# A change to a kernel

A Trainium2 kernel in raw Bass. Each change is traced through the code before it is run; then its result is given, and at the end why.

## The inputs

The reference program's inputs, by name, type and shape:

~~~text
x: float32 [4, 1024, 256]
ctx_768: float32 [4, 77, 192]
mask_BxS2_bk0: bool [4, 77]
L0_xattn_ln_x_g: float32 [192]
L0_xattn_ln_x_b: float32 [192]
L0_xattn_ln_l_g: float32 [256]
L0_xattn_ln_l_b: float32 [256]
L0_xattn_qn_g: float32 [64]
L0_xattn_kn_g: float32 [64]
L0_xattn_Wq: float32 [256, 256]
L0_xattn_Wkv: float32 [512, 192]
L0_xattn_Wlkv: float32 [512, 256]
L0_xattn_Wo: float32 [256, 256]
L0_xattn_bo: float32 [256]
L0_ffn_gate_w: float32 [64, 256]
L0_ffn_gate_bias: float32 [64]
L0_ffn_w_gate: float32 [64, 256, 128]
L0_ffn_w_up: float32 [64, 256, 128]
L0_ffn_w_down: float32 [64, 128, 256]
~~~

## The kernel

This version passes the check below. Parts that the changes do not touch are left out, as marked.

~~~python
from contextlib import ExitStack
import numpy as np
import concourse.bass as bass
from concourse import mybir
F32 = mybir.dt.float32
F32R = mybir.dt.float32r
BF16 = mybir.dt.bfloat16
U32 = mybir.dt.uint32
I32 = mybir.dt.int32
U8 = mybir.dt.uint8
ALU = mybir.AluOpType
ACT = mybir.ActivationFunctionType
AX = mybir.AxisListType
P = 128
B, S, D = 4, 1024, 256
NCTX, DCTX = 77, 192
H, DH = 4, 64
PR = H // 2
TPB = S // P
QT = 4
QW = QT * P
NKT = TPB + 1
NCP = NCTX + 1
NK = S + NCP
VW = DH + 1
VP = 3 * DH
NSC = 3
E, TOPK, G, TG, CAP = 64, 8, 8, 4, 256
EG = E // G
I = 128
ROUTE_SCALE = 2.5
NTOK = B * S
DUMP = CAP
ROW = D + 1 + E
LN_EPS = 1e-5
RMS_EPS = 1e-8
BIG = 1e30
MAGIC = 0x5F3759DF
SIDE = 3
RING = 8
JOIN_PARTS = 8
W_FREE = (16, 22, 39)
W_BUFS = W_FREE[-1]
NPR = 3
KEY_PAIRS = (NKT + 1) // 2
def key_order(b):
    return (0, 1, 2, 3, 4, 5, 6, 7, TPB) if b == 0 else (4, 5, 6, 7, 0, 1, 2, 3, TPB)
COST = {"z": {"act": 0.6}, "ln_turn": {"pe": 0.25, "act": 0.95}, "qk": {"pe": 1.75, "act": 1.2},
# ... lines 49 to 55 left out
        "group_ids": {"dve": 0.9}, "mask_groups": {"dve": 1.2}, "bar_groups": {"dve": 0.9}, "best": {"dve": 0.9},
        "replace": {"dve": 1.2}, "chosen": {"dve": 0.8}, "count": {"dve": 0.8}, "pos": {"pe": 0.6, "dve": 0.9},
        "slots": {"dve": 1.5}, "slot_ids": {"dve": 0.4}, "weights": {"dve": 1.2}, "scale_weights": {"dve": 1.0},
        "scat": {"pool": 1.3}, "scale": {"dve": 1.3}, "lag": {}}
SCORES, VALUES, COPIES = {"pe": 0.95, "act": 1.2}, {"pe": 1.75}, {"act": 2.4}
SLOT = 2.4
STATS_PIECES = 9
CHOICE = ("gates", "group_sums", "groups", "group_ids", "mask_groups", "bar_groups", "best", "replace", "chosen",
          "count", "pos", "slots", "slot_ids", "weights", "scale_weights")
FILLS = 4
HALF_SCATTERS = 16 * QT * TOPK
PHASE = 2 * NKT * PR
KEY_PACE = 4
ROOM = 1
START = -60
class Plan:
    def __init__(self):
        self.tasks, self.units, self.steps, self.blocks = [], [], [], []
        self.slots, self.load, self.at, self.newest = {}, {}, {}, {}
        order = [(b, x, pr) for b in range(B) for x in range(2) for pr in range(PR)]
        n_slots = PHASE * 2 * B
        for g in range(n_slots):
            self.fill(g, SCORES if g % 2 == 0 else VALUES)
            if g % (2 * NKT) == 2 * NKT - 1:
                self.fill(g, COPIES)
        self.keys(0, START, START, 3)
        self.maxima((0, 0, 0), START, -3)
        for n, blk in enumerate(order[1:]):
            self.scales(order[n], 2 * NKT * (n + 1))
        self.put(("residual", 0, 0), 0)
        for b in range(B):
            a = 2 * PHASE * b
            for n, blk in enumerate([(b, 0, 1), (b, 1, 0), (b, 1, 1)]):
                self.maxima(blk, a + 2 * NKT * n, a + 2 * NKT * (n + 1) - 4)
            if b + 1 < B:
                self.stats(b + 1, a - 10 if b else a)
                self.keys(b + 1, a, a + PHASE, KEY_PACE)
                self.maxima((b + 1, 0, 0), a + PHASE + 2 * NKT, a + 2 * PHASE - 4)
            for x in range(2):
                if (b, x) != (0, 0):
                    self.route((b, 0) if x else (b - 1, 1), a + PHASE * x + 4)
        for g in range(START, 0):
            for t in self.slots.get(g, ()):
                self.add(*t)
        self.add("scores", *order[0], 0)
        for g in range(n_slots):
            n, kt = g // 2, g // 2 % NKT
            if g % 2 == 0 and n + 1 < NKT * len(order):
                self.add("scores", *order[(n + 1) // NKT], (n + 1) % NKT)
            if g % 2:
                self.add("values", *order[n // NKT], kt)
            for t in self.slots.get(g, ()):
                self.add(*t)
            if g % 2 and kt == NKT - 1:
                self.add("o_copy", *order[n // NKT])
        for q in range(QT):
            self.add("scale", *order[-1], q)
        for g in sorted(self.slots):
            if g >= n_slots:
                for t in self.slots[g]:
                    self.add(*t)
        for t in self.route_tasks(B - 1, 1, parts=[(q, q + 1) for q in range(QT)]):
            self.add(*t)
            if t[0] == "scale_weights":
                for k in range(TOPK):
                    self.add("scat", B - 1, 1, t[3], k)
    def fill(self, g, cost):
        for e, c in cost.items():
            at = g
            while c > 0:
                have = self.load.get((e, at), 0.0)
                part = min(c, max(SLOT - have, 0.0))
                self.load[(e, at)] = have + part
                c -= part
                at += 1
    def put(self, t, first, after=(), room=ROOM):
        first = max([first, self.newest.get(t[0], first)] + [self.at[k] + hop for k, hop in after])
        cost = COST[t[0]]
        def over(g):
            return max([0.0] + [self.load.get((e, g), 0.0) + c - SLOT for e, c in cost.items()])
        g = min(range(first, first + room + 1), key=over)
        self.slots.setdefault(g, []).append(t)
        for e, c in cost.items():
            self.load[(e, g)] = self.load.get((e, g), 0.0) + c
        self.at[t] = self.newest[t[0]] = g
        return g
    def chain(self, tasks, first, after=(), pace=0):
        for n, t in enumerate(tasks):
            self.put(t, first + int(pace * n), after)
            after = [(t, 0 if n + 1 < len(tasks) and set(COST[tasks[n + 1][0]]) == set(COST[t[0]]) else 1)]
        return after
    def scales(self, blk, first):
        self.chain([("scale", *blk, q) for q in range(QT)], first + 1, pace=1)
    def stats(self, b, first):
        self.put(("x_next", b), first, [(("z", b - 1, TPB), 1)])
        self.chain([("stats", b, n) for n in range(STATS_PIECES)], first, [(("x_next", b), 4)])
    def keys(self, b, first, free, pace):
        begin = max(first, self.at[("stats", b, STATS_PIECES - 1)] + 1 if b else first)
        for pair in range(KEY_PAIRS):
            tiles = key_order(b)[2 * pair:2 * pair + 2]
            for j in tiles:
                n = key_order(b).index(j)
                self.put(("z", b, j), begin + int(pace * n), [(("v", b, key_order(b)[n - 2]), 1)] if n >= 2 else [])
                self.put(("ln_turn", b, j), first, [(("z", b, j), 1)])
                read = [(("lo", b, pair - 2), 1), (("ql", b, pair - 2), 1)] if pair >= 2 else []
                self.put(("qk", b, j), first, [(("ln_turn", b, j), 1)] + read)
                self.put(("v", b, j), first, [(("qk", b, j), 1)])
            after = self.chain([("rs", b, pair, n) for n in range(4)], first, [(("v", b, tiles[-1]), 1)])
            after = self.chain([("norm", b, pair)] + ([("norm_q", b, pair)] if pair < KEY_PAIRS - 1 else []), first, after)
            turned = [(("k_turn", b, key_order(b)[2 * pair - 1]), 1), (("ql", b, pair - 1), 1)] if pair else []
            self.put(("hi", b, pair), first, after + turned)
            self.put(("lo", b, pair), first, [(("hi", b, pair), 1)])
            if pair < KEY_PAIRS - 1:
                late = free if tiles[0] < QT else first
                self.put(("ql", b, pair), late, [(("lo", b, pair), 0)])
                for j in tiles:
                    self.put(("q_turn", b, j), late, [(("hi", b, pair), 1)])
            for j in tiles:
                self.put(("k_turn", b, j), first, [(("lo", b, pair), 1)])
        self.put(("kv_done", b), first, [(("k_turn", b, TPB), 1), (("ql", b, KEY_PAIRS - 2), 0)])
    def maxima(self, blk, first, due):
        b, x, pr = blk
        halves = (0, 1) if b == 0 else (1, 0)
        tasks = [("max", b, x, pr, t, half) for half in halves for t in range(QT)]
        tasks += [("max_ctx", b, x, 2 * pr), ("max_ctx", b, x, 2 * pr + 1)]
        if first > 0:
            first = max(first, self.at[("kv_done", b)] + 1)
        pace = max(due - 3 - first, 0) / len(tasks)
        after = [(("neg", *self.last_blk), 1)] if first > 0 else []
        for n, t in enumerate(tasks):
            made = [(("k_turn", b, QT * t[5] + QT - 1 if t[0] == "max" else TPB), 1), (("q_turn", b, QT * x + QT - 1), 1)]
            self.put(t, first + int(pace * n), after + made, 1)
        self.put(("neg", *blk), first, [(tasks[-1], 1), (tasks[-3], 1)], 0)
        self.put(("qb", *blk), first, [(("neg", *blk), 1), (("ql", b, KEY_PAIRS - 2), 1)], 0)
        self.last_blk = blk
    def route(self, half, first):
        b, x = half
        tasks = self.route_tasks(b, x)
        after = self.chain(tasks, first, [(("scale", b, x, PR - 1, QT - 1), 1)])
        for q in range(QT):
            for k in range(TOPK):
                self.put(("scat", b, x, q, k), self.at[tasks[-1]] + 1 + q * TOPK + k, after, 2)
    def add(self, kind, *args):
        if kind in ("ln_turn", "qk", "v", "q_turn", "k_turn", "max_ctx", "proj", "hn_turn", "logits", "pos"):
            self.units.append((kind, *args))
        if kind in ("max", "qb"):
            self.units += [(kind, *args, i) for i in range(2)]
        if kind == "scores":
            self.steps.append(args)
            if args[3] == 0:
                self.blocks.append(args[:3])
        self.tasks.append((kind, *args))
    def route_tasks(self, b, x, parts=((0, QT),)):
        out = [("proj", b, x, t) for t in range(QT)]
        out += [("store", b, x)] + [("hn_scale", b, x, n) for n in range(4)]
        out += [("hn", b, x, t) for t in range(QT)]
        if (b, x) != (B - 1, 1):
            out.append(("residual", b, 1) if x == 0 else ("residual", b + 1, 0))
        for t in range(QT):
            out.append(("hn_turn", b, x, t))
            if t:
                out.append(("logits", b, x, t - 1))
        out.append(("logits", b, x, QT - 1))
        for part in parts:
            out += [(kind, b, x, *part) for kind in CHOICE]
        return out
def build(nc, a, out):
    with ExitStack() as ctx:
        def sem(name):
            return ctx.enter_context(nc.semaphore(name))
        slot_rows = nc.dram_tensor("slot_rows", [E * CAP, ROW], F32).ap()
        odd_sum = nc.dram_tensor("odd_sum", [NTOK + DUMP, D], F32).ap()
        names = ["x_loaded", "ctx_loaded", "wqkv_in", "wkvx_in", "qk_g_in", "misc_in", "mask_loaded", "mask_made",
                 "const_made", "empty_made", "pads_made", "filled", "vec_step", "pool_step", "stats_done", "z_made", "unit_full",
                 "emptied_act", "emptied_vec", "squares_summed", "rs_made", "normed", "hi_made", "lo_made", "ql_made",
                 "kb_copied0", "kb_copied1", "neg_made", "scores_full", "probs_made", "values_done",
                 "o_copied", "o_scaled", "xres_loaded", "xres_based", "x2_stored", "hn_scaled", "hn_made", "sel_made",
                 "slots_made", "rows_made", "scattered0", "scattered1",
                 *[f"w_early{n}" for n in range(3)], *[f"w_loaded{n}" for n in range(W_BUFS)],
                 *[f"x_in{n}" for n in range(RING)], "rows_turned", "turned_copied", "gate_up", "silu_made", "h_made",
                 "y_full", "y_made", "added0", "added1", "joined"]
        program(nc, a, out, slot_rows, odd_sum, {n: sem(n) for n in names}, ctx)
def rsqrt(v, link, x, shifted, y, t, pieces=range(4)):
    if 0 in pieces:
        link(v.tensor_scalar(shifted, x.bitcast(U32), 1, None, ALU.logical_shift_right))
        link(v.tensor_scalar(y.bitcast(I32), shifted, -1.0, float(MAGIC), ALU.mult, ALU.add))
    for n in pieces:
        if n > 0:
            link(v.scalar_tensor_tensor(t, y, -0.5, y, ALU.mult, ALU.mult))
            link(v.tensor_tensor(t, t, x, ALU.mult))
            link(v.scalar_tensor_tensor(y, t, 1.5, y, ALU.add, ALU.mult))
def layernorm_stats(v, link, s, m, b, piece):
    eps_v, scale, scale2, half, shifted = (m[n] for n in ("st_v", "ln_s", "st_r", "st_t", "st_i"))
# ... lines 249 to 280 left out
def program(nc, a, out, slot_rows, odd_sum, s, ctx):
    def sb(name, shape, dt=F32):
        return ctx.enter_context(nc.sbuf_tensor(name, shape, dt))
    with ExitStack() as first:
        def sb_first(name, shape, dt=F32):
            return first.enter_context(nc.sbuf_tensor(name, shape, dt))
        pool_mem = sb_first("pool", [P, PR * NKT * VP + TPB * D + 4 * 2 * D])
        K = [sb_first("K0", [P, H, NK], F32R), sb_first("K1", [P, H, NK], F32R)]
# ... lines 289 to 292 left out
        probs = sb_first("probs", [P, NPR, 2, QW])
        oT = sb_first("oT", [P, PR, QW])
# ... lines 295 to 297 left out
        Kb = sb_first("Kb", [VW, H, NK], F32R)
        qbT = [sb_first("qbT0", [VW, 2, QW], F32R), sb_first("qbT1", [VW, 2, QW], F32R)]
# ... lines 300 to 323 left out
    V = [pool_mem[:, 0:x_at].rearrange("p (g t d) -> p g t d", g=PR, t=NKT), V1[:]]
    den = sb("den", [P, QW])
# ... lines 326 to 343 left out
    bnC, mvC = sb("bnC", [P, QT, 6]), sb("mvC", [P, QT, 2])
    c_v, c_y, c_t, c_nb = (sb(n, [P, QT]) for n in ("c_v", "c_y", "c_t", "c_nb"))
    c_i = sb("c_i", [P, QT], U32)
# ... lines 347 to 361 left out
    ps_s = ctx.enter_context(nc.psum_tensor("ps_s", [P, NSC, QW], F32))
    ps_o = ctx.enter_context(nc.psum_tensor("ps_o", [P, 2, QW], F32))
    ps_u = ctx.enter_context(nc.psum_tensor("ps_u", [P, SIDE, 512], F32))
    m = locals()
    def parts(t, count, size):
        return [t[:, size * n:size * (n + 1)] for n in range(count)]
    w_at = parts(pool_2, 8, 3 * D) + parts(K0_2, 5, 3 * D) + parts(Q1a_2, 2, 3 * D) + parts(QL1a_2, 1, 3 * D)
# ... lines 369 to 380 left out
    plan = Plan()
    units, steps, blocks = plan.units, plan.steps, plan.blocks
    unit_no = {u: i for i, u in enumerate(units)}
    step_no = {u: i for i, u in enumerate(steps)}
    block_no = {u: i for i, u in enumerate(blocks)}
    logit_units = [u for u in units if u[0] == "logits"]
    turn_units = [u for u in units if u[0] == "hn_turn"]
    pos_units = [u for u in units if u[0] == "pos"]
    part_no = {(*u[1:3], q): n for n, u in enumerate(pos_units) for q in range(u[3], u[4])}
    def owner(u):
        return "vec" if u[0] in ("max", "max_ctx", "proj", "pos") else "act"
# ... lines 392 to 394 left out
    def bank(u):
        return ps_u[:, unit_no[u] % SIDE, :]
    def wait_full(eng, u):
        eng.wait_ge(s["unit_full"], unit_no[u] + 1)
    def wait_empty(eng, u):
        eng.wait_ge(s["emptied_" + owner(u)], emptied[unit_no[u]])
    def wait_block(eng, blk):
        eng.wait_ge(s["values_done"], NKT * (block_no[blk] + 1))
    def rows_of(j):
        return P if j < TPB else NCTX
    def queries(b, x):
        return (Q0, QL0) if x == 0 else (Q1[b % 2], QL1[b % 2])
    quarters = st[:].rearrange("p c a (g e) d -> p (c a g) (e d)", e=2).rearrange("p k (f d) -> p k f d", f=4)
    def raw_pairs(at):
        return raw[:, at % 2].rearrange("p c a (g e) d -> p (c a g) e d", e=2)
    def made(b, j, each=NKT, of=1):
        return each * b + key_order(b).index(j) // of
    def of_tiles(pair):
        return slice(0, 4 * PR) if pair < KEY_PAIRS - 1 else slice(2 * PR, 3 * PR)
    def ql_count(at):
        return (KEY_PAIRS - 1) * (at // KEY_PAIRS) + min(at % KEY_PAIRS + 1, KEY_PAIRS - 1)
    def keys_of(pair):
        return slice(2 * PR, of_tiles(pair).stop)
    def norms(r, at, pair):
        flat = r[:, at % 2].rearrange("p c a h -> p (c a h)")
        return flat if pair < KEY_PAIRS - 1 else flat[:, 2 * H:3 * H]
# ... lines 421 to 423 left out
    with ExitStack() as inner, nc.Block() as block:
        inner.enter_context(nc.allow_non_contiguous_dma(reason="small constants"))
        @block.sync
        def _(sp):
            def fill_slots(half):
                mine = slice(half * E // 2, (half + 1) * E // 2)
                sp.dma_start(slot_rows.rearrange("(e p t) r -> p e (t r)", p=P, t=2)[:, mine, :],
                             empty.rearrange("p t r -> p (t r)").unsqueeze(1).to_broadcast([P, E // 2, 2 * ROW])
                             ).then_inc(s["filled"], 16)
            def copy_kb(b, pr):
                for h in range(2 * pr, 2 * pr + 2):
                    high = slice(0, DH) if h % 2 == 0 else slice(DH, 2 * DH)
                    sp.dma_start(Kb[0:DH, h, 0:NK].bitcast(F32), K[b % 2][high, h, :].bitcast(F32)
                                 ).then_inc(s[f"kb_copied{pr}"], 16)
            sp.dma_start(xin, x_dram[0]).then_inc(s["x_loaded"], 16)
            sp.dma_start(xctx[:], a["ctx"][0]).then_inc(s["ctx_loaded"], 16)
            for dst, src in ((ln_g, a["ln_g"]), (ln_b, a["ln_b"]), (wqkv, a["wqkv"])):
                sp.dma_start(dst[:], src).then_inc(s["wqkv_in"], 16)
            sp.dma_start(qk_g[:], a["qk_g"].to_broadcast([P, 2 * DH])).then_inc(s["qk_g_in"], 16)
            for dst, src in ((lx_g, a["lx_g"]), (lx_b, a["lx_b"]), (wkvx, a["wkvx"])):
                sp.dma_start(dst[:], src).then_inc(s["wkvx_in"], 16)
            sp.dma_start(mask_u8[:], a["mask_col"].rearrange("b n o -> n (b o)")).then_inc(s["mask_loaded"], 16)
            sp.dma_start(mask_row8[:], a["mask_row"].rearrange("b o n -> o b n")).then_inc(s["mask_loaded"], 16)
# ... lines 447 to 452 left out
            for t in plan.tasks:
# ... lines 454 to 459 left out
                    copy_kb(b, 0)
                    if b == 0:
                        copy_kb(0, 1)
                elif kind == "o_copy" and t[2:] == (1, 1):
                    b = t[1]
                    if b + 1 < B:
                        wait_block(sp, t[1:])
                        copy_kb(b + 1, 1)
                    if b == B - 2:
                        sp.wait_ge(s["z_made"], NKT * B)
                        sp.wait_ge(s["lo_made"], KEY_PAIRS * B)
                        sp.wait_ge(s["ql_made"], (KEY_PAIRS - 1) * B)
                        for e in range(W_FREE[0]):
                            sp.dma_start(w_at[e], a["wexp"][e]).then_inc(s["w_early0"], 16)
                elif kind == "o_copy" and t[1:] == (B - 1, 0, PR - 1):
                    wait_block(sp, t[1:])
                    sp.wait_ge(s["squares_summed"], NKT * B)
                    for e in range(W_FREE[0], W_FREE[1]):
                        sp.dma_start(w_at[e], a["wexp"][e]).then_inc(s["w_early1"], 16)
                elif kind == "store":
                    b, x = t[1:]
                    wait_empty(sp, ("proj", b, x, QT - 1))
                    sp.dma_start(out_dram[b][:, QT * x:QT * x + QT, :], xres[:]).then_inc(s["x2_stored"], 16)
                elif kind == "residual":
# ... lines 484 to 504 left out
            def load_rows(e):
                sp.dma_start(xr[e % RING], slots_dram[e]).then_inc(s[f"x_in{e % RING}"], 16)
# ... lines 507 to 520 left out
            def link(ins):
                nonlocal n_pool
                n_pool += 1
                ins.then_inc(s["pool_step"], 1)
                pool.wait_ge(s["pool_step"], n_pool)
# ... lines 526 to 547 left out
            def scatter(b, x, q, k):
                n = part_no[(b, x, q)]
                if k == 0:
                    pool.wait_ge(s["slots_made"], n + 1)
                    pool.wait_ge(s["rows_made"], n + 1)
                    pool.wait_ge(s["hn_made"], QT * (2 * b + x) + q + 1)
                    pool.wait_ge(s["filled"], 16 * FILLS)
                pool.indirect_dma_start(
                    out=slot_rows, out_offset=bass.IndirectOffsetOnAxis(ap=slot_idx[x][:, q, k:k + 1], axis=0),
                    in_=rows[x][:, q, :], in_offset=None, bounds_check=E * CAP - 1,
                    oob_is_err=False).then_inc(s[f"scattered{x}"], 16)
# ... lines 559 to 631 left out
        def _(pe):
            def free_bank(u):
                if unit_no[u] >= SIDE:
                    wait_empty(pe, units[unit_no[u] - SIDE])
            pe.wait_ge(s["const_made"], 1)
            for t in plan.tasks:
# ... lines 638 to 707 left out
                elif kind == "qb":
                    b, x, pr = t[1:]
                    pe.wait_ge(s["neg_made"], 2 * PR * b + PR * x + pr + 1)
                    pe.wait_ge(s["ql_made"], (KEY_PAIRS - 1) * (b + 1))
                    for hh in range(2):
# ... lines 713 to 715 left out
                                             queries(b, x)[1][:, 2 * pr + hh, tile, :].bitcast(F32), ident[:])
                        i.then_inc(s["unit_full"], 1)
                elif kind == "scores":
                    b, x, pr, kt = t[1:]
                    n = step_no[t[1:]]
                    rk = rows_of(kt)
                    if kt == 0:
                        wait_empty(pe, ("qb", b, x, pr, 1))
                        if x == 0:
                            pe.wait_ge(s[f"kb_copied{pr}"], 32 * (b + 1))
                            if b == 0:
                                pe.wait_ge(s["pads_made"], 2)
                    for hh in range(2):
                        h, u = 2 * pr + hh, 2 * n + hh
                        dst = ps_s[0:rk, u % NSC, :]
                        if u >= NSC:
                            pe.wait_ge(s["probs_made"], u - NSC + 1)
                        pe.matmul(dst, K[b % 2][:, h, kt * P:kt * P + rk], queries(b, x)[0][:, h, :], start=True,
                                  stop=False)
                        pe.matmul(dst, Kb[:, h, kt * P:kt * P + rk], qbT[block_no[(b, x, pr)] % 2][:, hh, :],
                                  start=False, stop=True).then_inc(s["scores_full"], 1)
                elif kind == "values":
                    b, x, pr, kt = t[1:]
                    n = step_no[t[1:]]
                    rk = rows_of(kt)
                    if kt == 0:
                        if n == 0:
                            pe.wait_ge(s["pads_made"], 4)
                        else:
                            pe.wait_ge(s["o_copied"], block_no[(b, x, pr)])
                    for hh in range(2):
                        pe.wait_ge(s["probs_made"], 2 * n + hh + 1)
                        i = pe.matmul(ps_o[:, hh, :], V[b % 2][0:rk, pr, kt, DH * hh:DH * hh + P],
                                      probs[0:rk, n % NPR, hh, :], start=(kt == 0), stop=(kt == NKT - 1))
                    i.then_inc(s["values_done"], 1)
                elif kind == "proj":
                    b, x, tile = t[1:]
                    pe.wait_ge(s["o_scaled"], QT * block_no[(b, x, PR - 1)] + tile + 1)
                    if (b, x, tile) == (0, 0, 0):
                        pe.wait_ge(s["misc_in"], 16 * 4)
# ... lines 756 to 785 left out
            def turn(e):
                pe.wait_ge(s[f"x_in{e % RING}"], 16 * (e // RING + 1))
                if e >= 2:
                    pe.wait_ge(s["turned_copied"], e - 1)
                for k in range(2):
                    for t in range(2):
                        i = pe.transpose(ps_x[:, e % 2, k, t * P:(t + 1) * P], xr[e % RING][:, t, k * P:(k + 1) * P],
                                         ident[:])
                i.then_inc(s["rows_turned"], 1)
# ... lines 795 to 809 left out
            def down(e):
                pe.wait_ge(s["h_made"], e + 1)
                if e >= 2:
                    pe.wait_ge(s["y_made"], e - 1)
                for t in range(2):
                    i = pe.matmul(ps_y[:, e % 2, t, :], hid[e % 2][:, t * P:(t + 1) * P],
                                  w_at[e % W_BUFS][:, 4 * I:4 * I + D], start=True, stop=True)
                i.then_inc(s["y_full"], 1)
# ... lines 818 to 827 left out
        def _(act):
            for t in plan.tasks:
# ... lines 830 to 891 left out
                elif kind == "q_turn":
# ... lines 893 to 895 left out
                    if b and j == 0:
                        wait_block(act, (b - 1, 0, PR - 1))
                    act.activation(dst[:, :, at * P:(at + 1) * P], bank(t).rearrange("p (h q) -> p h q", h=H), ACT.Copy
                                   ).then_inc(s["emptied_act"], 1)
# ... lines 900 to 905 left out
                elif kind == "qb":
                    b, x, pr = t[1:]
                    n = block_no[(b, x, pr)]
                    if n >= 2:
                        wait_block(act, blocks[n - 2])
                    for hh in range(2):
                        wait_full(act, (*t, hh))
                        act.activation(qbT[n % 2][:, hh, :], bank((*t, hh))[0:VW, :], ACT.Copy
                                       ).then_inc(s["emptied_act"], 1)
                elif kind == "scores":
                    b, x, pr, kt = t[1:]
                    n = step_no[t[1:]]
                    if n >= NPR:
                        act.wait_ge(s["values_done"], n - NPR + 1)
                    if b == 0 and kt == TPB:
                        act.wait_ge(s["mask_made"], 1)
                    rk = rows_of(kt)
                    for hh in range(2):
                        u = 2 * n + hh
                        act.wait_ge(s["scores_full"], u + 1)
                        if kt < TPB:
                            act.activation(probs[:, n % NPR, hh, :], ps_s[:, u % NSC, :], ACT.Exp
                                           ).then_inc(s["probs_made"], 1)
                        else:
                            act.activation(probs[0:rk, n % NPR, hh, :], ps_s[0:rk, u % NSC, :], ACT.Exp,
                                           bias=mask_bias[:, b:b + 1]).then_inc(s["probs_made"], 1)
                elif kind == "o_copy":
                    b, x, pr = t[1:]
                    n = block_no[t[1:]]
                    wait_block(act, t[1:])
                    if pr == 0 and n:
                        wait_full(act, ("proj", *blocks[n - 1][:2], QT - 1))
                    if n:
                        act.wait_ge(s["o_scaled"], QT * n)
                    for hh in range(2):
                        mine, other = slice(DH * hh, DH * (hh + 1)), slice(DH * (1 - hh), DH * (2 - hh))
                        act.activation(oT[mine, pr, :], ps_o[mine, hh, :], ACT.Copy)
                        i = act.activation(den[mine, :], ps_o[other, hh, :], ACT.Copy)
                    i.then_inc(s["o_copied"], 1)
                elif kind == "hn":
                    b, x, tile = t[1:]
                    if tile == 0:
                        act.wait_ge(s["hn_scaled"], 2 * b + x + 1)
                        if b == 0:
                            act.wait_ge(s["filled"], 16 * FILLS)
                        else:
                            act.wait_ge(s[f"scattered{x}"], HALF_SCATTERS * b)
                    act.activation(rows[x][:, tile, 0:D], xres[:, tile, :], ACT.Identity,
                                   scale=c_y[:, tile:tile + 1], bias=c_nb[:, tile:tile + 1]).then_inc(s["hn_made"], 1)
                elif kind == "hn_turn":
                    n = turn_units.index(t)
                    if n >= 2:
                        wait_full(act, logit_units[n - 2])
                    act.activation(hnT[:, n % 2, :, :], bank(t)[:, 0:2 * P].rearrange("p (c q) -> p c q", c=2),
                                   ACT.Copy).then_inc(s["emptied_act"], 1)
                elif kind == "logits":
                    b, x, tile = t[1:]
# ... lines 963 to 966 left out
            def copy(e):
                act.wait_ge(s["rows_turned"], e + 1)
                if e >= 2:
                    act.wait_ge(s["gate_up"], e - 1)
                act.activation(xT[e % 2], ps_x[:, e % 2, :, :], ACT.Copy).then_inc(s["turned_copied"], 1)
            def gate_of(e):
                act.wait_ge(s["gate_up"], e + 1)
                if e >= 2:
                    act.wait_ge(s["h_made"], e - 1)
                act.activation(silu[e % 2], ps_g[:, e % 2, 0, :], ACT.Silu).then_inc(s["silu_made"], 1)
# ... lines 977 to 984 left out
        def _(v):
            n_vec = 0
            def link(ins):
                nonlocal n_vec
                n_vec += 1
                ins.then_inc(s["vec_step"], 1)
                v.wait_ge(s["vec_step"], n_vec)
# ... lines 992 to 1007 left out
            for t in plan.tasks:
# ... lines 1009 to 1048 left out
                elif kind == "neg":
# ... lines 1050 to 1053 left out
                    v.tensor_scalar(queries(b, x)[1][:, 2 * pr:2 * pr + 2, :, DH:VW], mx[:].unsqueeze(3), -1.0, None,
                                    ALU.mult).then_inc(s["neg_made"], 1)
                elif kind == "scale":
                    b, x, pr, tile = t[1:]
                    mine = slice(P * tile, P * (tile + 1))
                    v.wait_ge(s["o_copied"], block_no[t[1:4]] + 1)
                    link(v.reciprocal(den[:, mine], den[:, mine]))
                    v.tensor_tensor(oT[:, pr, mine], oT[:, pr, mine], den[:, mine], ALU.mult
                                    ).then_inc(s["o_scaled"], 1)
# ... lines 1063 to 1068 left out
                    link(v.bn_stats(bnC[:, tile, :], xres[:, tile, :]))
                    link(v.bn_aggr(mvC[:, tile, :], bnC[:, tile, :]))
                elif kind == "hn_scale":
                    b, x, piece = t[1:]
                    if piece == 0:
                        if 2 * b + x:
                            v.wait_ge(s["hn_made"], QT * (2 * b + x))
                        link(v.tensor_scalar(c_v[:], mvC[:, :, 1], LN_EPS, None, ALU.add))
                    rsqrt(v, link, c_v[:], c_i[:], c_y[:], c_t[:], (piece,))
                    if piece == 3:
                        v.scalar_tensor_tensor(c_nb[:], mvC[:, :, 0], -1.0, c_y[:], ALU.mult, ALU.mult
                                               ).then_inc(s["hn_scaled"], 1)
                elif kind == "gates":
                    n_part += 1
                    wait_empty(v, ("logits", b, x, tiles.stop - 1))
                    link(v.tensor_scalar(sc_, th[:, tiles, :], 1.0, 0.5, ALU.add, ALU.mult))
                    link(v.tensor_tensor(sfc_, sc_, gate_bias[:].unsqueeze(1).to_broadcast([P, n_tiles, E]), ALU.add))
# ... lines 1086 to 1175 left out
            def hidden(e):
                v.wait_ge(s["silu_made"], e + 1)
                if e >= 2:
                    v.wait_ge(s["y_full"], e - 1)
                v.tensor_tensor(hid[e % 2], silu[e % 2], ps_g[:, e % 2, 1, :], ALU.mult).then_inc(s["h_made"], 1)
            def weigh(e):
                r = e % RING
                v.wait_ge(s["y_full"], e + 1)
                if e >= RING:
                    v.wait_ge(s[f"added{e % 2}"], 32 * ((e - RING) // 2 + 1))
                for t in range(2):
                    v.tensor_scalar(y_out[r][:, t, :], ps_y[:, e % 2, t, :], xr[r][:, t, D + 1 + e:D + 2 + e], None, ALU.mult)
                v.tensor_copy(row_ids[:, r, :].unsqueeze(2), xr[r][:, :, D:D + 1]).then_inc(s["y_made"], 1)
# ... lines 1189 to 1193 left out
def kernel(x, ctx_768, mask_BxS2_bk0, L0_xattn_ln_x_g, L0_xattn_ln_x_b, L0_xattn_ln_l_g, L0_xattn_ln_l_b,
# ... lines 1195 to 1198 left out
    def chunks(wt, rows):
        return wt.reshape(-1, rows, wt.shape[-1]).transpose(1, 0, 2)
# ... lines 1201 to 1224 left out
    for name, value in data.items():
        arrays[f"in_{name}"] = np.ascontiguousarray(value)
        aps[name] = nc.dram_tensor(f"in_{name}", value.shape, mybir.dt.from_np(value.dtype),
                                   kind="ExternalInput").ap()
    out = nc.dram_tensor("out_rows", (NTOK + DUMP, D), F32, kind="ExternalOutput").ap()
# ... lines 1230 to 1233 left out
~~~

## The check

Each version is built for the chip and then run in the instruction-level simulator with its race detector on. The run must end, and the outputs must be finite and agree with the reference within bounds. A version can fail by a data race, a semaphore race, a deadlock, NaN or inf, wrong values, a read of memory that it has not written, or a refusal by the build. The simulator fills memory that was never written with NaN and refuses most reads of bytes that still belong to an earlier tile.

## Change 1, to the kernel above

~~~diff
--- before.py
+++ after.py
@@ -56,7 +56,7 @@
         "group_ids": {"dve": 0.9}, "mask_groups": {"dve": 1.2}, "bar_groups": {"dve": 0.9}, "best": {"dve": 0.9},
         "replace": {"dve": 1.2}, "chosen": {"dve": 0.8}, "count": {"dve": 0.8}, "pos": {"pe": 0.6, "dve": 0.9},
         "slots": {"dve": 1.5}, "slot_ids": {"dve": 0.4}, "weights": {"dve": 1.2}, "scale_weights": {"dve": 1.0},
-        "scat": {"pool": 1.3}, "scale": {"dve": 1.3}, "lag": {}}
+        "scat": {"pool": 1.2}, "scale": {"dve": 1.3}, "lag": {}}
 SCORES, VALUES, COPIES = {"pe": 0.95, "act": 1.2}, {"pe": 1.75}, {"act": 2.4}
 SLOT = 2.4
 STATS_PIECES = 9
@@ -68,20 +68,32 @@
 KEY_PACE = 4
 ROOM = 1
 START = -60
+HALVES = ((0, QT // 2), (QT // 2, QT))
+LAST = (B - 1, 1, PR - 1)
+def passes_of(blk):
+    return HALVES if blk == LAST else ((0, QT),)
 class Plan:
     def __init__(self):
-        self.tasks, self.units, self.steps, self.blocks = [], [], [], []
-        self.slots, self.load, self.at, self.newest = {}, {}, {}, {}
+        self.tasks, self.units, self.steps, self.blocks, self.passes = [], [], [], [], []
+        self.slots, self.load, self.at, self.newest, self.routed = {}, {}, {}, {}, []
         order = [(b, x, pr) for b in range(B) for x in range(2) for pr in range(PR)]
         n_slots = PHASE * 2 * B
+        last = n_slots - 2 * NKT
         for g in range(n_slots):
-            self.fill(g, SCORES if g % 2 == 0 else VALUES)
+            if g < last:
+                self.fill(g, SCORES if g % 2 == 0 else VALUES)
+            else:
+                self.fill(g, {e: (SCORES.get(e, 0.0) + VALUES.get(e, 0.0)) / 2 for e in ("pe", "act")})
             if g % (2 * NKT) == 2 * NKT - 1:
                 self.fill(g, COPIES)
+        steps = [(*blk, kt, *part) for blk in order for part in passes_of(blk) for kt in range(NKT)]
+        value_slot = [2 * n + 1 if 2 * n + 1 < last else last + n - last // 2 for n in range(len(steps))]
         self.keys(0, START, START, 3)
         self.maxima((0, 0, 0), START, -3)
-        for n, blk in enumerate(order[1:]):
-            self.scales(order[n], 2 * NKT * (n + 1))
+        for n, blk in enumerate(order[:-1]):
+            self.scales(blk, 2 * NKT * (n + 1), 0, QT)
+        for n, part in enumerate(HALVES):
+            self.scales(LAST, last + NKT * (n + 1), *part)
         self.put(("residual", 0, 0), 0)
         for b in range(B):
             a = 2 * PHASE * b
@@ -94,31 +106,28 @@
             for x in range(2):
                 if (b, x) != (0, 0):
                     self.route((b, 0) if x else (b - 1, 1), a + PHASE * x + 4)
+        for n, part in enumerate(HALVES):
+            self.route((B - 1, 1), last + NKT * (n + 1), *part)
         for g in range(START, 0):
             for t in self.slots.get(g, ()):
                 self.add(*t)
-        self.add("scores", *order[0], 0)
+        self.add("scores", *steps[0])
+        n = 0
         for g in range(n_slots):
-            n, kt = g // 2, g // 2 % NKT
-            if g % 2 == 0 and n + 1 < NKT * len(order):
-                self.add("scores", *order[(n + 1) // NKT], (n + 1) % NKT)
-            if g % 2:
-                self.add("values", *order[n // NKT], kt)
+            if (g % 2 == 0 or g >= last) and n + 1 < len(steps):
+                self.add("scores", *steps[n + 1])
+            done = value_slot[n] == g
+            if done:
+                self.add("values", *steps[n])
+                n += 1
             for t in self.slots.get(g, ()):
                 self.add(*t)
-            if g % 2 and kt == NKT - 1:
-                self.add("o_copy", *order[n // NKT])
-        for q in range(QT):
-            self.add("scale", *order[-1], q)
+            if done and steps[n - 1][3] == NKT - 1:
+                self.add("o_copy", *steps[n - 1][:3], *steps[n - 1][4:])
         for g in sorted(self.slots):
             if g >= n_slots:
                 for t in self.slots[g]:
                     self.add(*t)
-        for t in self.route_tasks(B - 1, 1, parts=[(q, q + 1) for q in range(QT)]):
-            self.add(*t)
-            if t[0] == "scale_weights":
-                for k in range(TOPK):
-                    self.add("scat", B - 1, 1, t[3], k)
     def fill(self, g, cost):
         for e, c in cost.items():
             at = g
@@ -144,8 +153,8 @@
             self.put(t, first + int(pace * n), after)
             after = [(t, 0 if n + 1 < len(tasks) and set(COST[tasks[n + 1][0]]) == set(COST[t[0]]) else 1)]
         return after
-    def scales(self, blk, first):
-        self.chain([("scale", *blk, q) for q in range(QT)], first + 1, pace=1)
+    def scales(self, blk, first, q0, q1):
+        self.chain([("scale", *blk, q) for q in range(q0, q1)], first + 1, pace=1)
     def stats(self, b, first):
         self.put(("x_next", b), first, [(("z", b - 1, TPB), 1)])
         self.chain([("stats", b, n) for n in range(STATS_PIECES)], first, [(("x_next", b), 4)])
@@ -188,13 +197,18 @@
         self.put(("neg", *blk), first, [(tasks[-1], 1), (tasks[-3], 1)], 0)
         self.put(("qb", *blk), first, [(("neg", *blk), 1), (("ql", b, KEY_PAIRS - 2), 1)], 0)
         self.last_blk = blk
-    def route(self, half, first):
+    def route(self, half, first, t0=0, t1=QT):
         b, x = half
-        tasks = self.route_tasks(b, x)
-        after = self.chain(tasks, first, [(("scale", b, x, PR - 1, QT - 1), 1)])
-        for q in range(QT):
-            for k in range(TOPK):
-                self.put(("scat", b, x, q, k), self.at[tasks[-1]] + 1 + q * TOPK + k, after, 2)
+        parts = [(t, t + 1) for t in range(t0, t1)] if t0 else [(t0, t1)]
+        after = self.chain(self.route_tasks(b, x, t0, t1), first, [(("scale", b, x, PR - 1, t1 - 1), 1)])
+        for part in parts:
+            tasks = [(kind, b, x, *part) for kind in CHOICE]
+            self.routed = self.chain(tasks, first, after + self.routed)
+            for q in range(*part):
+                for k in range(TOPK):
+                    n = (q - part[0]) * TOPK + k
+                    wait = n // 2 if (b, x) >= (B - 2, 1) else n
+                    self.put(("scat", b, x, q, k), self.at[tasks[-1]] + 1 + wait, self.routed, 2)
     def add(self, kind, *args):
         if kind in ("ln_turn", "qk", "v", "q_turn", "k_turn", "max_ctx", "proj", "hn_turn", "logits", "pos"):
             self.units.append((kind, *args))
@@ -203,22 +217,24 @@
         if kind == "scores":
             self.steps.append(args)
             if args[3] == 0:
-                self.blocks.append(args[:3])
+                self.passes.append(args[:3] + args[4:])
+                if args[4] == 0:
+                    self.blocks.append(args[:3])
         self.tasks.append((kind, *args))
-    def route_tasks(self, b, x, parts=((0, QT),)):
-        out = [("proj", b, x, t) for t in range(QT)]
-        out += [("store", b, x)] + [("hn_scale", b, x, n) for n in range(4)]
-        out += [("hn", b, x, t) for t in range(QT)]
+    def route_tasks(self, b, x, t0, t1):
+        tiles = range(t0, t1)
+        out = [("proj", b, x, t) for t in tiles]
+        if t1 == QT:
+            out.append(("store", b, x))
+        out += [("hn_scale", b, x, n, t0, t1) for n in range(4)]
+        out += [("hn", b, x, t) for t in tiles]
         if (b, x) != (B - 1, 1):
             out.append(("residual", b, 1) if x == 0 else ("residual", b + 1, 0))
-        for t in range(QT):
+        for t in tiles:
             out.append(("hn_turn", b, x, t))
-            if t:
+            if t > t0:
                 out.append(("logits", b, x, t - 1))
-        out.append(("logits", b, x, QT - 1))
-        for part in parts:
-            out += [(kind, b, x, *part) for kind in CHOICE]
-        return out
+        return out + [("logits", b, x, t1 - 1)]
 def build(nc, a, out):
     with ExitStack() as ctx:
         def sem(name):
@@ -383,6 +399,7 @@
     unit_no = {u: i for i, u in enumerate(units)}
     step_no = {u: i for i, u in enumerate(steps)}
     block_no = {u: i for i, u in enumerate(blocks)}
+    pass_no = {u: i for i, u in enumerate(plan.passes)}
     logit_units = [u for u in units if u[0] == "logits"]
     turn_units = [u for u in units if u[0] == "hn_turn"]
     pos_units = [u for u in units if u[0] == "pos"]
@@ -398,8 +415,10 @@
         eng.wait_ge(s["unit_full"], unit_no[u] + 1)
     def wait_empty(eng, u):
         eng.wait_ge(s["emptied_" + owner(u)], emptied[unit_no[u]])
+    def wait_pass(eng, blk, q0, q1):
+        eng.wait_ge(s["values_done"], NKT * (pass_no[(*blk, q0, q1)] + 1))
     def wait_block(eng, blk):
-        eng.wait_ge(s["values_done"], NKT * (block_no[blk] + 1))
+        wait_pass(eng, blk, *passes_of(blk)[-1])
     def rows_of(j):
         return P if j < TPB else NCTX
     def queries(b, x):
@@ -460,10 +479,10 @@
                     copy_kb(b, 0)
                     if b == 0:
                         copy_kb(0, 1)
-                elif kind == "o_copy" and t[2:] == (1, 1):
+                elif kind == "o_copy" and t[2:4] == (1, 1):
                     b = t[1]
                     if b + 1 < B:
-                        wait_block(sp, t[1:])
+                        wait_block(sp, t[1:4])
                         copy_kb(b + 1, 1)
                     if b == B - 2:
                         sp.wait_ge(s["z_made"], NKT * B)
@@ -471,8 +490,8 @@
                         sp.wait_ge(s["ql_made"], (KEY_PAIRS - 1) * B)
                         for e in range(W_FREE[0]):
                             sp.dma_start(w_at[e], a["wexp"][e]).then_inc(s["w_early0"], 16)
-                elif kind == "o_copy" and t[1:] == (B - 1, 0, PR - 1):
-                    wait_block(sp, t[1:])
+                elif kind == "o_copy" and t[1:4] == (B - 1, 0, PR - 1):
+                    wait_block(sp, t[1:4])
                     sp.wait_ge(s["squares_summed"], NKT * B)
                     for e in range(W_FREE[0], W_FREE[1]):
                         sp.dma_start(w_at[e], a["wexp"][e]).then_inc(s["w_early1"], 16)
@@ -716,9 +735,9 @@
                                              queries(b, x)[1][:, 2 * pr + hh, tile, :].bitcast(F32), ident[:])
                         i.then_inc(s["unit_full"], 1)
                 elif kind == "scores":
-                    b, x, pr, kt = t[1:]
+                    b, x, pr, kt, q0, q1 = t[1:]
                     n = step_no[t[1:]]
-                    rk = rows_of(kt)
+                    rk, mine = rows_of(kt), slice(P * q0, P * q1)
                     if kt == 0:
                         wait_empty(pe, ("qb", b, x, pr, 1))
                         if x == 0:
@@ -727,26 +746,26 @@
                                 pe.wait_ge(s["pads_made"], 2)
                     for hh in range(2):
                         h, u = 2 * pr + hh, 2 * n + hh
-                        dst = ps_s[0:rk, u % NSC, :]
+                        dst = ps_s[0:rk, u % NSC, mine]
                         if u >= NSC:
                             pe.wait_ge(s["probs_made"], u - NSC + 1)
-                        pe.matmul(dst, K[b % 2][:, h, kt * P:kt * P + rk], queries(b, x)[0][:, h, :], start=True,
+                        pe.matmul(dst, K[b % 2][:, h, kt * P:kt * P + rk], queries(b, x)[0][:, h, mine], start=True,
                                   stop=False)
-                        pe.matmul(dst, Kb[:, h, kt * P:kt * P + rk], qbT[block_no[(b, x, pr)] % 2][:, hh, :],
+                        pe.matmul(dst, Kb[:, h, kt * P:kt * P + rk], qbT[block_no[(b, x, pr)] % 2][:, hh, mine],
                                   start=False, stop=True).then_inc(s["scores_full"], 1)
                 elif kind == "values":
-                    b, x, pr, kt = t[1:]
+                    b, x, pr, kt, q0, q1 = t[1:]
                     n = step_no[t[1:]]
-                    rk = rows_of(kt)
+                    rk, mine = rows_of(kt), slice(P * q0, P * q1)
                     if kt == 0:
                         if n == 0:
                             pe.wait_ge(s["pads_made"], 4)
                         else:
-                            pe.wait_ge(s["o_copied"], block_no[(b, x, pr)])
+                            pe.wait_ge(s["o_copied"], pass_no[(b, x, pr, q0, q1)])
                     for hh in range(2):
                         pe.wait_ge(s["probs_made"], 2 * n + hh + 1)
-                        i = pe.matmul(ps_o[:, hh, :], V[b % 2][0:rk, pr, kt, DH * hh:DH * hh + P],
-                                      probs[0:rk, n % NPR, hh, :], start=(kt == 0), stop=(kt == NKT - 1))
+                        i = pe.matmul(ps_o[:, hh, mine], V[b % 2][0:rk, pr, kt, DH * hh:DH * hh + P],
+                                      probs[0:rk, n % NPR, hh, mine], start=(kt == 0), stop=(kt == NKT - 1))
                     i.then_inc(s["values_done"], 1)
                 elif kind == "proj":
                     b, x, tile = t[1:]
@@ -913,8 +932,8 @@
                         act.activation(qbT[n % 2][:, hh, :], bank((*t, hh))[0:VW, :], ACT.Copy
                                        ).then_inc(s["emptied_act"], 1)
                 elif kind == "scores":
-                    b, x, pr, kt = t[1:]
-                    n = step_no[t[1:]]
+                    b, x, pr, kt, q0, q1 = t[1:]
+                    n, mine = step_no[t[1:]], slice(P * q0, P * q1)
                     if n >= NPR:
                         act.wait_ge(s["values_done"], n - NPR + 1)
                     if b == 0 and kt == TPB:
@@ -924,28 +943,30 @@
                         u = 2 * n + hh
                         act.wait_ge(s["scores_full"], u + 1)
                         if kt < TPB:
-                            act.activation(probs[:, n % NPR, hh, :], ps_s[:, u % NSC, :], ACT.Exp
+                            act.activation(probs[:, n % NPR, hh, mine], ps_s[:, u % NSC, mine], ACT.Exp
                                            ).then_inc(s["probs_made"], 1)
                         else:
-                            act.activation(probs[0:rk, n % NPR, hh, :], ps_s[0:rk, u % NSC, :], ACT.Exp,
+                            act.activation(probs[0:rk, n % NPR, hh, mine], ps_s[0:rk, u % NSC, mine], ACT.Exp,
                                            bias=mask_bias[:, b:b + 1]).then_inc(s["probs_made"], 1)
                 elif kind == "o_copy":
-                    b, x, pr = t[1:]
-                    n = block_no[t[1:]]
-                    wait_block(act, t[1:])
+                    b, x, pr, q0, q1 = t[1:]
+                    n, mine = block_no[t[1:4]], slice(P * q0, P * q1)
+                    wait_pass(act, t[1:4], q0, q1)
                     if pr == 0 and n:
                         wait_full(act, ("proj", *blocks[n - 1][:2], QT - 1))
                     if n:
                         act.wait_ge(s["o_scaled"], QT * n)
                     for hh in range(2):
-                        mine, other = slice(DH * hh, DH * (hh + 1)), slice(DH * (1 - hh), DH * (2 - hh))
-                        act.activation(oT[mine, pr, :], ps_o[mine, hh, :], ACT.Copy)
-                        i = act.activation(den[mine, :], ps_o[other, hh, :], ACT.Copy)
+                        own, other = slice(DH * hh, DH * (hh + 1)), slice(DH * (1 - hh), DH * (2 - hh))
+                        act.activation(oT[own, pr, mine], ps_o[own, hh, mine], ACT.Copy)
+                        i = act.activation(den[own, mine], ps_o[other, hh, mine], ACT.Copy)
                     i.then_inc(s["o_copied"], 1)
                 elif kind == "hn":
                     b, x, tile = t[1:]
+                    part = [q0 for q0, q1 in passes_of((b, x, PR - 1))]
+                    if tile in part:
+                        act.wait_ge(s["hn_scaled"], 2 * b + x + 1 + part.index(tile))
                     if tile == 0:
-                        act.wait_ge(s["hn_scaled"], 2 * b + x + 1)
                         if b == 0:
                             act.wait_ge(s["filled"], 16 * FILLS)
                         else:
@@ -1056,7 +1077,9 @@
                 elif kind == "scale":
                     b, x, pr, tile = t[1:]
                     mine = slice(P * tile, P * (tile + 1))
-                    v.wait_ge(s["o_copied"], block_no[t[1:4]] + 1)
+                    its_pass = [k for k in passes_of(t[1:4])
+                                if k[0] <= tile < k[1]]
+                    v.wait_ge(s["o_copied"], pass_no[(*t[1:4], *its_pass[0])] + 1)
                     link(v.reciprocal(den[:, mine], den[:, mine]))
                     v.tensor_tensor(oT[:, pr, mine], oT[:, pr, mine], den[:, mine], ALU.mult
                                     ).then_inc(s["o_scaled"], 1)
@@ -1069,14 +1092,14 @@
                     link(v.bn_stats(bnC[:, tile, :], xres[:, tile, :]))
                     link(v.bn_aggr(mvC[:, tile, :], bnC[:, tile, :]))
                 elif kind == "hn_scale":
-                    b, x, piece = t[1:]
+                    b, x, piece, t0, t1 = t[1:]
                     if piece == 0:
-                        if 2 * b + x:
+                        if 2 * b + x and t0 == 0:
                             v.wait_ge(s["hn_made"], QT * (2 * b + x))
-                        link(v.tensor_scalar(c_v[:], mvC[:, :, 1], LN_EPS, None, ALU.add))
-                    rsqrt(v, link, c_v[:], c_i[:], c_y[:], c_t[:], (piece,))
+                        link(v.tensor_scalar(c_v[:, t0:t1], mvC[:, t0:t1, 1], LN_EPS, None, ALU.add))
+                    rsqrt(v, link, c_v[:, t0:t1], c_i[:, t0:t1], c_y[:, t0:t1], c_t[:, t0:t1], (piece,))
                     if piece == 3:
-                        v.scalar_tensor_tensor(c_nb[:], mvC[:, :, 0], -1.0, c_y[:], ALU.mult, ALU.mult
+                        v.scalar_tensor_tensor(c_nb[:, t0:t1], mvC[:, t0:t1, 0], -1.0, c_y[:, t0:t1], ALU.mult, ALU.mult
                                                ).then_inc(s["hn_scaled"], 1)
                 elif kind == "gates":
                     n_part += 1
~~~

### Trace

1. Hunks in order.
 - `COST`: `scat` 1.3 to 1.2; planner weight only.
 - `HALVES`, `LAST`, `passes_of`: the last block (3,1,1) becomes two query passes, tiles 0-1 and 2-3.
 - `Plan.__init__`: new `steps`, `value_slot`, `passes`, `routed`; the last 18 slots hold one value step each and, but for the very last slot, one score step; the hand-made tail goes.
 - `scales`, `route`, `route_tasks`, `add`: tile ranges; choice parts (0,2), (2,3), (3,4) for half (3,1); choices chained through `self.routed`.
 - `pass_no`, `wait_pass`, `wait_block`: `values_done` counted by pass.
 - SP: `t[2:4]`, `t[1:4]` for longer `o_copy` tasks.
 - PE scores and values: column slice `mine` of `ps_s`, `ps_o`, `probs`, `qbT`; `o_copied` waited by pass.
 - ACT scores, `o_copy`, `hn`: same slices on `probs`, `oT`, `den`; `hn_scaled` waited per part.
 - DVE `scale`, `hn_scale`: pass wait; slices of `c_v`, `c_i`, `c_y`, `c_t`, `c_nb`, `mvC`.

2. Does the step loop run off its list or skip a step? `PHASE` = 2·9·2 = 36, `n_slots` = 288, `last` = 270. Steps: 15·9 + 18 = 153. `value_slot[134]` = 269, `value_slot[135]` = 270, `value_slot[152]` = 287. Trips: g=0 adds scores 1; g=1 values 0. g=268 (n=134) adds scores 135; g=269 values 134; g=270 adds scores 136, then values 135. g=286 adds scores 152 and values 151; g=287 adds values 152 and the loop ends. `value_slot[153]` is never indexed. Every value follows its score.

3. Are pass and block tables keyed alike? A step is (b,x,pr,kt,q0,q1). `args[:3] + args[4:]` gives (b,x,pr,q0,q1), which `pass_no[(*blk, q0, q1)]` uses. `args[4] == 0` adds a block once, so there are 16 blocks and 17 passes. The `o_copy` task carries `steps[n - 1][:3]` and `[4:]`, matching its unpacking.

4. Could the split passes tear PSUM accumulation? Pass 15 writes `ps_o[:, hh, 0:256]`, pass 16 columns 256:512 of the same bank. The Trainium skill's PSUM page says a first matmul clears the whole bank's bits, not data. At pass 16's kt=0 PE has `pe.wait_ge(s["o_copied"], pass_no[...])` = 16. ACT's copy of pass 15 makes that count 16 and carries the increment on its last activation, on a strict FIFO engine. So the old half is finished and read before the bits go, and no read meets the write in that bank. ACT itself waits `values_done` ≥ 9·16 = 144, steps 0..143. The counts agree.

5. `ps_s`: u = 2n+hh, bank u%3, wait `probs_made` ≥ u-2. For n=144, u=288, this is 286, the increment of activation u=285, the previous user of bank 0. Both matmuls of a group write the same `mine`, so start and stop pair. `probs[n % 3]`: ACT waits `values_done` ≥ n-2, so step n-3 has been consumed. Values read exactly the columns ACT wrote for that step, so columns from an older pass never enter.

6. Can `o_copy` at slot 278 wait for something later in the plan? It comes once values 143 are placed at `value_slot[143]` = 278. It needs `o_scaled` ≥ 60, the scales of block 14. Those start at 271 with pace 1 and room 1, so lie by about 275, before 278. The copy of block 14 stands at 269, before them. Scales of LAST: tiles 0-1 from 280, after 278; tiles 2-3 from 289, after the second copy at 287. No inversion there.

7. `den` and `oT`: the second copy writes columns 256:512 while DVE may still scale 0:256, disjoint bytes. The first copy overwrites `den[:, 0:256]` only after `o_scaled` 60. `oT` row pr=1 was last read by proj (3,0); ACT passed `wait_full(act, ("proj", ...))` at block 14's copy, earlier on its queue. DVE's tile 1 takes `its_pass[0]` = (0,2), waiting `o_copied` 16; tile 2 waits 17. PE proj tile 1 waits 60+1+1 = 62, which two tiles of scale supply; tile 2 waits 63.

8. Does `hn` read its scale too early? `hn_scaled` gets one increment per half through seven halves, then two. Tile 0 of (3,1) waits 8, tile 2 waits 9; part.index(2) = 1. For any other half `part` is [0] and the count is the old one. The dropped `hn_made` wait for t0=2 is covered by the t0=0 piece, which waited 28 on the same DVE queue; nobody reads c_y[:, 2:4] afterwards until count 9. `mvC` slices 2:4 come from linked `bn_aggr` of proj tiles 2-3, placed before in the chain. The rsqrt pieces cannot mix: `newest` keeps one kind monotone, and appending keeps slot order.

9. `xres`: residual (3,1) sits in route (3,0), which begins near 258 and reaches it by about 277 even if every placement slips; proj (3,1,0) is at 282 or later. Its DVE and SP waits are partly left out. Proj tiles 2-3 touch other tiles than those ACT reads. The store is emitted only with t1 == QT, after proj 3, with `wait_empty`.

10. Turn buffers: hn_turn tile 2 is the 31st turn unit (index 30), waiting for logits index 28, tile 0. Could the second half's turn precede the first half's logits? It starts at least eight slots later through the same chain of kinds, and load after 288 is light, so inversion looks unlikely. Bank rotation follows task order on every engine, since `unit_no` comes from the same list.

11. Choices: could parts mix scratch? `self.chain(tasks, first, after + self.routed)` starts each part after the previous `scale_weights`. Choice (3,0) should end near 285-290, and gates (0,2) comes after it. `part_no` derives from `u[3], u[4]`: parts 7, 8, 9, consistent with `n + 1` waits if DVE counts parts. A two-tile part is a size the old plan (four or one) never used; most of the code for it is left out, though `n_tiles` and `tiles` in gates are general.

12. Scatter totals: 4·8 per half still, each 16, so `HALF_SCATTERS` = 512 holds. Pool's scatter keeps its slots, rows and `hn_made` waits, and `newest["scat"]` keeps half order. `scat` of (2,1) precedes the `scattered1` ≥ 1536 that `hn` (3,1,0) needs.

13. SP: for b=3 `o_copy` matches `(1, 1)` twice, but both inner tests are false. For b=2 the task appears once, so the weight load is not doubled. `wait_block` resolves to the last pass. Later tail waits are left out; PE has passed `o_scaled` 64 at proj 3, which already implies both copies.

14. Forecast. No printed line yields a fault. The riskiest access is the second pass's start matmul into the shared `ps_o` bank, closed by the `o_copied` ≥ 16 wait. Remaining doubt lies in the unseen two-tile choice code and plan order past slot 280. A pass is expected.

Verdict before the run: it passes the check (chance of passing: 84 in 100).

### Result

The version passed the check.

## Why change 1 passed

A near version failed with a data race:

~~~text
PsumBankConflict: PSUM bank conflict (core 0): PE WRITE(ps_o) and the earlier Activation READ(ps_o) both use PSUM bank 3, partitions 0-31, and nothing orders them: the earlier instruction is Activation instruction #787 and engine PE is only synchronized with Activation instructions through #785.
Prior Instruction I-8780 : ACT Activation wait:S[o_scaled]>=60 out=[dt.float32@oT_set+512:[[1024, 64], [1, 256]]] in=[dt.float32@ps_o_set:[[1024, 64], [1, 256]], 0, 1, 0] func=ActivationFunctionType.Copy 
[cut]
~~~

From that version to this one:

~~~diff
--- before.py
+++ after.py
@@ -57,5 +57,5 @@
         "replace": {"dve": 1.2}, "chosen": {"dve": 0.8}, "count": {"dve": 0.8}, "pos": {"pe": 0.6, "dve": 0.9},
         "slots": {"dve": 1.5}, "slot_ids": {"dve": 0.4}, "weights": {"dve": 1.2}, "scale_weights": {"dve": 1.0},
-        "scat": {"pool": 1.3}, "scale": {"dve": 1.3}, "lag": {}}
+        "scat": {"pool": 1.2}, "scale": {"dve": 1.3}, "lag": {}}
 SCORES, VALUES, COPIES = {"pe": 0.95, "act": 1.2}, {"pe": 1.75}, {"act": 2.4}
 SLOT = 2.4
@@ -201,13 +201,13 @@
         b, x = half
         parts = [(t, t + 1) for t in range(t0, t1)] if t0 else [(t0, t1)]
-        after = self.chain(self.route_tasks(b, x, t0, t1), first, [(("scale", b, x, PR - 1, t1 - 1), 1)] + self.routed)
+        after = self.chain(self.route_tasks(b, x, t0, t1), first, [(("scale", b, x, PR - 1, t1 - 1), 1)])
         for part in parts:
             tasks = [(kind, b, x, *part) for kind in CHOICE]
-            after = self.chain(tasks, first, after)
+            self.routed = self.chain(tasks, first, after + self.routed)
             for q in range(*part):
                 for k in range(TOPK):
                     n = (q - part[0]) * TOPK + k
-                    self.put(("scat", b, x, q, k), self.at[tasks[-1]] + 1 + (n // 2 if b == B - 1 else n), after, 2)
-        self.routed = after
+                    wait = n // 2 if (b, x) >= (B - 2, 1) else n
+                    self.put(("scat", b, x, q, k), self.at[tasks[-1]] + 1 + wait, self.routed, 2)
     def add(self, kind, *args):
         if kind in ("ln_turn", "qk", "v", "q_turn", "k_turn", "max_ctx", "proj", "hn_turn", "logits", "pos"):
@@ -762,5 +762,5 @@
                             pe.wait_ge(s["pads_made"], 4)
                         else:
-                            pe.wait_ge(s["o_copied"], block_no[(b, x, pr)])
+                            pe.wait_ge(s["o_copied"], pass_no[(b, x, pr, q0, q1)])
                     for hh in range(2):
                         pe.wait_ge(s["probs_made"], 2 * n + hh + 1)
~~~

The last block now runs as two passes that share each `ps_o` bank: columns 0:256, then 256:512. The second pass's first matmul may write only after ACT has copied the first pass out. The line that keeps this is `pe.wait_ge(s["o_copied"], pass_no[(b, x, pr, q0, q1)])`. For the second pass `pass_no` is 16, so PE waits for the sixteenth copy, which is the first pass's; its increment sits on the last of the four activations.

The near version kept `block_no[(b, x, pr)]`, which is 15 for both passes, so the wait was already met by the copy of the block before. Its message fits: PE writes `ps_o` while the Activation read `I-8780`, waiting `o_scaled` >= 60 and copying 256 columns, is unordered, with PE synchronized only through Activation #785 and the read at #787. That read is the first pass's copy. Disjoint columns do not help: the Trainium skill's PSUM page counts a collision by bank and 32-partition quadrant, and the message names bank 3, partitions 0-31. The plan edits that also differ between the two versions do not change this count.

The trace in hindsight. The forecast was right. Step 4 decided it: it computed the wait as 16 and tied it to the first pass's copy on the shared bank, the very race of the near version. Step 9 (residual waits), step 11 (two-tile choice code) and step 13 (SP tail waits) rested partly on left-out lines, and steps 9 to 11 estimated slots ("about 277", "looks unlikely") instead of forming them. The pass settles those doubts for the simulator's check only; chip behaviour is not run.

To carry over. When a block is split into passes that reuse one PSUM bank, recount every wait indexed by block and confirm that the second pass waits for the first pass's read-out, even where the columns are disjoint.
